# A change to a kernel

A Trainium2 kernel in raw Bass. Each change is traced through the code before it is run; then its result is given, and at the end why.

## The inputs

From the reference program:

~~~python
kernel_name = 'mk_xattn_ffn_d2_seqx_r8_51dac0'
~~~

The reference program's inputs, by name, type and shape:

~~~text
x: float32 [128, 64, 128]
ctx_1024: float32 [128, 64, 128]
L0_xattn_Wq: float32 [128, 128]
L0_xattn_bq: float32 [128]
L0_xattn_Wk: float32 [128, 128]
L0_xattn_bk: float32 [128]
L0_xattn_Wv: float32 [128, 128]
L0_xattn_bv: float32 [128]
L0_xattn_Wo: float32 [128, 128]
L0_xattn_bo: float32 [128]
L0_xattn_Wg: float32 [128, 1]
L0_xattn_ln_q_g: float32 [128]
L0_xattn_ln_q_b: float32 [128]
L0_xattn_ln_kv_g: float32 [128]
L0_xattn_ln_kv_b: float32 [128]
L0_xattn_ln_o_g: float32 [128]
L0_xattn_ln_o_b: float32 [128]
L0_ffn_w1_w: float32 [512, 128]
L0_ffn_w1_s: float32 [512]
L0_ffn_w2_w: float32 [512, 128]
L0_ffn_w2_s: float32 [512]
L0_ffn_h1_w: float32 [512, 512]
L0_ffn_h1_s: float32 [512]
L0_ffn_h2_w: float32 [512, 512]
L0_ffn_h2_s: float32 [512]
L0_ffn_w3_w: float32 [128, 512]
L0_ffn_w3_s: float32 [128]
L1_xattn_w_q: float32 [128, 128]
L1_xattn_b_q: float32 [128]
L1_xattn_w_k: float32 [128, 128]
L1_xattn_b_k: float32 [128]
L1_xattn_w_v: float32 [128, 128]
L1_xattn_b_v: float32 [128]
L1_xattn_w_o: float32 [128, 128]
L1_xattn_b_o: float32 [128]
L1_ffn_W1: float32 [128, 512]
L1_ffn_b1: float32 [512]
L1_ffn_W2: float32 [512, 128]
L1_ffn_b2: float32 [128]
~~~

## The kernel

This version passes the check below. Parts that the changes do not touch are left out, as marked.

~~~python
from contextlib import ExitStack
import concourse.bass as bass
from concourse import mybir
ALU = mybir.AluOpType
ACT = mybir.ActivationFunctionType
AX = mybir.AxisListType
F32 = mybir.dt.float32
F32R = mybir.dt.float32r
BF16 = mybir.dt.bfloat16
I32 = mybir.dt.int32
P = 128
EPS = 1e-5
# ... lines 13 to 18 left out
UNROLL = 4
UNIT_TILES = 2
UNIT = UNIT_TILES * P
# ... lines 22 to 24 left out
def wait(eng, sem, count):
    if isinstance(count, int) and count <= 0:
        return
    eng.wait_ge(sem, count)
def span(i, width):
    return slice(i * width, (i + 1) * width) if isinstance(i, int) else bass.ds(i * width, width)
class Steps:
    def __init__(self, total, lead, lag, unroll):
        self.total, self.first, self.last, self.unroll = total, -lead, total + lag, unroll
# ... lines 34 to 43 left out
    def on(self, i):
        return not isinstance(i, int) or 0 <= i < self.total
CHUNK_TILES = 4
CHUNK = CHUNK_TILES * P
class Front:
    def __init__(self, nc, ctx, name, slots):
        def sb(part, shape, dt=F32):
            return ctx.enter_context(nc.sbuf_tensor(f"{name}_{part}", shape, dt))
        def sem(part):
            return ctx.enter_context(nc.semaphore(f"{name}_{part}"))
# ... lines 54 to 57 left out
        self.rstd = sb("rstd", [P, slots, CHUNK_TILES])
        self.normed = sb("normed", [P, slots, CHUNK_TILES, P])
# ... lines 60 to 68 left out
def front_measure(nc, t, front, dve, i, s, chunk=None):
    chunk = i if chunk is None else chunk
    for k in range(CHUNK_TILES):
        last = nc.vector.bn_stats(front.stats[:, s, k, :], t.x[:, span(chunk * CHUNK_TILES + k, P)])
# ... lines 73 to 77 left out
        last = nc.vector.bn_aggr(front.moments[:, s, k, :], front.stats[:, s, k, :])
    last.then_inc(front.stats_chain, 1)
def front_spread(nc, t, front, dve, i, s):
    dve.wait_ge(front.stats_chain, 2 * i + 2)
    wait(dve, front.rstd_ready, i + 1 - front.slots)
    nc.vector.tensor_scalar(front.spread[:, s, :], front.moments[:, s, :, 1], EPS, None, ALU.add).then_inc(front.spread_ready, 1)
def front_power(nc, t, front, pool, i, s):
    pool.wait_ge(front.spread_ready, i + 1)
    wait(pool, front.norm_ready, i + 1 - front.slots)
    nc.gpsimd.tensor_tensor(front.rstd[:, s, :], front.spread[:, s, :], t.minus_half[:, 0:CHUNK_TILES],
                            ALU.pow).then_inc(front.rstd_ready, 1)
def front_normalise(nc, t, front, dve, i, s, chunk=None):
# ... lines 90 to 92 left out
    for k in range(CHUNK_TILES):
        last = nc.vector.tensor_scalar(front.normed[:, s, k, :], t.x[:, span(chunk * CHUNK_TILES + k, P)],
                                       front.moments[:, s, k, 0:1], front.rstd[:, s, k:k + 1], ALU.subtract, ALU.mult)
    last.then_inc(front.norm_ready, 1)
def front_turn_in(nc, t, front, pe, i, s, bank, own_bank=False):
# ... lines 98 to 100 left out
    for k in range(CHUNK_TILES):
        last = nc.tensor.transpose(bank[:, k * P:(k + 1) * P], front.normed[:, s, k, :], t.ident[:, :])
# ... lines 103 to 107 left out
def front_split_in(nc, t, front, dve, i, s, bank):
    dve.wait_ge(front.x_hi_ready, i + 1)
    nc.vector.tensor_tensor(front.x_lo[:, s, :], bank, front.x_hi[:, s, :].bitcast(F32), ALU.subtract).then_inc(front.x_lo_ready, 1)
# ... lines 111 to 118 left out
               {2 * n + 6: FF0_GROUPS + n for n in range(FF_GROUPS - FF0_GROUPS)})
LOAD_AHEAD = 4
EARLY_UNITS = 3
# ... lines 122 to 127 stand in the diff
    return (i + 3) % Q_SLOTS
def k_slot(i):
    return Q_SLOTS + i % K_SLOTS
class Opening:
# ... lines 132 to 138 stand in the diff
        self.cols_loaded = sem("cols_loaded")
        self.l0_loaded = sem("l0_loaded")
        self.l1_loaded = sem("l1_loaded")
# ... lines 142 to 146 left out
        self.bias_done = sem("bias_done")
# ... lines 148 to 155 left out
    first, last = (t.load_steps + [X_EARLY])[n:n + 2]
    eng.dma_start(t.x[:, first * P:last * P], t.x_in[:, first * P:last * P]).then_inc(t.tiles_loaded[n], 16)
def open_scalar(nc, t, a, op, act):
# ... lines 159 to 162 left out
    act.dma_start(t.rows[:, :, :].rearrange("p n d -> p (n d)"),
                  a["rows"].rearrange("(a n) -> a n", a=1).to_broadcast([P, 4 * P])).then_inc(op.l1_loaded, 16)
# ... lines 165 to 171 left out
    clear_values(nc, t, op, slice(FIRST_SLOTS, UNROLL))
# ... lines 173 to 185 left out
def split_weights_lo(nc, t, op, dve, layer, j):
    early, late = splits(layer, j)
    for g in (*early, *late):
        dve.wait_ge(op.hi_taken, g + 1)
        nc.vector.tensor_tensor(t.w_lo[:, g, :], t.w_raw[:, g, :], t.w_hi[:, g, :].bitcast(F32), ALU.subtract).then_inc(op.lo_taken, 1)
# ... lines 191 to 200 left out
def open_gpsimd(nc, t, op, pool):
    nc.gpsimd.memset(t.ident[:, :], 0.0).then_inc(op.zeros_ready, 1)
# ... lines 203 to 206 left out
    nc.gpsimd.affine_select(out=t.ident[:, :], in_=t.ident[:, :], compare_op=ALU.not_equal, fill=1.0,
# ... lines 208 to 212 left out
        last = engine.memset(t.v_by_head[b * SEQ:(b + 1) * SEQ, slots, :, c0:c0 + 1], 1.0)
    return last
def clear_operands(nc, t, op, slots):
    for part in slots:
        wide = t.qk_sets[:, part, :, :].rearrange("p s m u -> p (s m u)").rearrange("p (a n) -> p a n", n=512)
        last = nc.scalar.activation(wide, t.blank[:, :].unsqueeze(1).to_broadcast([P, (part.stop - part.start) * SETS * UNIT // 512, 512]), ACT.Copy)
    last.then_inc(op.slots_cleared, 1)
def clear_values(nc, t, op, slots):
    wide = t.v_by_head[:, slots, :, :].rearrange("p s h c -> p s (h c)")
    width = UNIT_TILES * HEADS * PAIR_COLS
    for s in range(FIRST_SLOTS):
        last = nc.scalar.activation(wide[:, s, :].rearrange("p (a n) -> p a n", n=512),
                                    t.blank[:, :].unsqueeze(1).to_broadcast([P, width // 512, 512]), ACT.Copy)
    last.then_inc(op.slots_cleared, 1)
def open_tensor(nc, t, op, pe):
# ... lines 228 to 230 left out
    pe.wait_ge(op.chain, op.WIDENED)
    for n, (weight, col) in enumerate(((0, "ln_q_b"), (1, "ln_kv_b"), (2, "ln_kv_b"))):
        nc.tensor.matmul(op.ps[:, n:n + 1], t.wa[:, 0, weight, :], t.cols[:, c[col]:c[col] + 1], start=True, stop=True)
# ... lines 234 to 239 stand in the diff
def open_value_rows(nc, t, op, pe):
    pe.wait_ge(op.chain, op.VALUE_WIDE)
    pe.wait_ge(op.l1_loaded, 32)
    for n in range(2):
        last = nc.tensor.matmul(op.ps[:, span(n, P)], op.wide[:, n, :], t.wa[:, n, 3, :], start=True, stop=True)
    last.then_inc(op.bias_done, 1)
def open_counts(nc, t, op, dve):
    dve.wait_ge(op.ident_ready, 1)
    row_of = t.ident[:, :].rearrange("p (g c e) -> p g c e", g=GROUPS, c=4)
    for b in range(PER_TILE):
        nc.vector.tensor_reduce(out=op.piece_row[:, b:b + 1], in_=row_of[:, :, 0:PARTS, b], op=ALU.add, axis=AX.XY)
    nc.vector.tensor_copy(t.ident_16[:, :], t.ident[:, :]).then_inc(op.chain, 1)
def open_values(nc, t, op, dve):
    dve.wait_ge(op.cols_loaded, 16)
    ln_q_b = t.cols[:, COLS["ln_q_b"]:COLS["ln_q_b"] + 1]
    nc.vector.tensor_copy(op.wide[:, 2, :], ln_q_b.to_broadcast([P, P])).then_inc(op.chain, 1)
def open_weights(nc, t, op, dve):
    c = {name: t.cols[:, n:n + 1] for name, n in COLS.items()}
    s = float(HEAD_DIM) ** -0.5
    nc.vector.tensor_tensor(t.gate_col[:, :], c["Wg"], c["ln_q_g"], ALU.mult)
    nc.vector.tensor_copy(t.qk_bias[:, 1, 1:2], c["b_k"])
    nc.vector.memset(t.v_by_head[:, 0:FIRST_SLOTS, :, :], 0.0).then_inc(op.chain, 1)
    dve.wait_ge(op.bias_done, 1)
    nc.vector.tensor_tensor(op.sums[:, 0:1], op.ps[:, 0:1], c["bq"], ALU.add)
    nc.vector.tensor_tensor(t.qk_bias[:, 0, 1:2], op.ps[:, 1:2], c["bk"], ALU.add)
    nc.vector.tensor_tensor(op.sums[:, 1:2], op.ps[:, 2:3], c["bv"], ALU.add)
    nc.vector.tensor_scalar(t.gate_nb[:, :], op.ps[:, 3:4], -1.0, None, ALU.mult).then_inc(op.chain, 1)
    nc.vector.tensor_scalar(t.wa[:, 0, 0, :], t.wa[:, 0, 0, :], c["ln_q_g"], s, ALU.mult, ALU.mult)
# ... lines 268 to 273 stand in the diff
    value_ones(nc.vector, t, slice(0, FIRST_SLOTS))
    for b in range(PER_TILE):
        nc.vector.tensor_scalar(t.halves[:, b, :], op.piece_row[:, b:b + 1].to_broadcast([P, SEQ]), -1.0, None, ALU.mult)
    nc.vector.tensor_copy(op.wide[:, 0, :], op.sums[:, 1:2].to_broadcast([P, P]))
    nc.vector.tensor_copy(op.wide[:, 1, :], b_v.to_broadcast([P, P])).then_inc(op.chain, 1)
# ... lines 279 to 285 stand in the diff
def attention(nc, block, t, a, layer, front):
    gated = layer == 0
    T = t.tiles
    N = T // UNIT_TILES
    wq, wk, wv, wo = (t.wa[:, layer, n, :] for n in range(4))
    NORMS = 2 if gated else 1
    POWERS = 3 if gated else 1
# ... lines 293 to 295 left out
    CLOSING = 10
    TURNED, CTX, QKT = 3, 5, 5
# ... lines 298 to 301 left out
    def on(i):
        return 0 <= i < N
    def upto(count):
        return min(count, N)
    def landed(i, slots, copies):
        return 16 * copies * (i // slots + 1)
    with ExitStack() as ctx:
        def sb(name, shape, dt=F32):
            return ctx.enter_context(nc.sbuf_tensor(f"{name}{layer}", shape, dt))
        def psum(name, n=1):
            return ctx.enter_context(nc.psum_tensor(f"{name}{layer}", [P, 512 * n], F32))
        def sem(name):
            return ctx.enter_context(nc.semaphore(f"{name}{layer}"))
        stats = sb("stats", [P, UNROLL, NORMS, UNIT_TILES, 6])
        moments = sb("moments", [P, UNROLL, NORMS, UNIT_TILES, 2])
        if not gated:
            spread = sb("spread", [P, UNROLL, POWERS, UNIT_TILES])
            rstd = sb("rstd", [P, UNROLL, POWERS, UNIT_TILES])
        top = sb("top", [P, 2, 2, HEADS])
        if not gated:
            turned = sb("turned", [P, TURNED, NORMS, UNIT])
            ctx_in = sb("ctx_in", [P, CTX, UNIT_TILES, P])
            qk_t = sb("qk_t", [P, QKT, 2, UNIT])
# ... lines 325 to 327 left out
        if gated:
            ctx_in = sb("ctx_in", [P, CTX, UNIT_TILES, P])
            turned = sb("turned", [P, TURNED, NORMS, UNIT])
        normed = sb("normed", [P, 2, NORMS, UNIT_TILES, P])
        if gated:
            qk_t = sb("qk_t", [P, QKT, 2, UNIT])
        qk_sets, shift = t.qk_sets, t.shift
        rest = sb("rest", [P, GROUPS, 2 * SETS])
        pieces = sb("pieces", [P, 2, P], BF16)
        prob_t = sb("prob_t", [P, 2, GROUPS, UNIT_TILES, SETS, SEQ])
        av = sb("av", [P, GROUPS, P])
# ... lines 339 to 344 stand in the diff
            y_stats = sb("y_stats", [P, 2, UNIT_TILES, 6])
            y_moments = sb("y_moments", [P, UNROLL, UNIT_TILES, 2])
            y_gain = sb("y_gain", [P, 2, UNIT_TILES, P])
            spread = sb("spread", [P, UNROLL, POWERS, UNIT_TILES])
            rstd = sb("rstd", [P, UNROLL, POWERS, UNIT_TILES])
        ps_w = t.ps_w
        ps_av = psum("ps_av")
        ps_mid = psum("ps_mid")
# ... lines 353 to 359 left out
        normed_ready = sem("normed_ready")
# ... lines 361 to 364 left out
        qk_landed = [sem(f"qk_landed{s}_") for s in range(UNROLL)]
# ... lines 366 to 382 left out
        y_done = sem("y_done")
        y_taken = sem("y_taken")
        biased = sem("biased")
# ... lines 386 to 391 stand in the diff
            y_chain = sem("y_chain")
            y_spread_ready = sem("y_spread_ready")
            y_gain_ready = sem("y_gain_ready")
            y_scaled = sem("y_scaled")
            x_done = sem("x_done")
# ... lines 397 to 402 left out
        def scatter(queue, i, sets):
            s = i % UNROLL
# ... lines 405 to 409 left out
        def tensor_parts(pe):
            def project(i):
                if not gated:
                    wait(pe, ctx_landed[i % CTX], landed(i, CTX, 1))
                from_ctx = turned[:, i % TURNED, 1, :] if gated else ctx_in[:, i % CTX, :, :].rearrange("p k d -> p (k d)")
# ... lines 415 to 422 stand in the diff
                i = turned_unit
                if on(i):
                    wait(pe, shift_landed[i % 2], landed(i, 2, PER_TILE))
                    wait(pe, top_ready, 2 * min(i + 2, N - 1) + turned_half + 1)
                    wait(pe, exp_done, 2 * (i - 1) + turned_half + 1)
                    for b in range(PER_TILE):
                        for g in (2 * turned_half, 2 * turned_half + 1):
                            rows = slice(32 * g, 32 * (g + 1))
                            nc.tensor.matmul(ps_w[b * SEQ:(b + 1) * SEQ, g * 512:(g + 1) * 512], t.halves[rows, b, :],
                                             shift[rows, i % 2, :], start=True, stop=False)
                if on(unit):
                    wait(pe, qk_landed[unit % UNROLL], landed(unit, UNROLL, SETS))
# ... lines 435 to 437 left out
                for k in range(UNIT_TILES):
                    for b in range(PER_TILE):
                        at = slice((PER_TILE * k + b) * SEQ, (PER_TILE * k + b + 1) * SEQ)
                        for g in range(GROUPS):
                            rows = slice(32 * g, 32 * (g + 1))
# ... lines 443 to 453 left out
            def turn_in(i, j):
                if on(i) and i >= READY:
                    pe.wait_ge(normed_ready, i + 1 - READY)
# ... lines 457 to 460 left out
                    wait(pe, pieces_taken, upto(j + 1))
                    for n in range(NORMS):
                        for k in range(UNIT_TILES):
                            last = nc.tensor.transpose(ps_turn[:, (2 * n + k) * P:(2 * n + k + 1) * P],
                                                       normed[:, i % 2, n, k, :], t.ident[:, :])
                    last.then_inc(in_t_done, 1)
            def first_products(outputs):
                pe.wait_ge(front.x_lo_ready, 1)
                pe.wait_ge(exp_done, 2 * N)
                for o in outputs:
                    if o == 3:
                        pe.wait_ge(front.x_lo_ready, 2)
                    cols = slice(o * P, (o + 1) * P)
# ... lines 474 to 482 left out
            def step(j):
# ... lines 484 to 488 left out
                if on(i):
# ... lines 490 to 493 left out
                    for k in range(UNIT_TILES):
                        for g in range(GROUPS):
                            for c in range(SETS):
                                last = nc.tensor.matmul(ps_av[PAIR_COLS * c:PAIR_COLS * (c + 1), g * P + k * SEQ:g * P + (k + 1) * SEQ],
                                                        t.v_by_head[:, i % UNROLL, k * HEADS + g * SETS + c, :],
# ... lines 499 to 501 left out
                if on(i):
                    pe.wait_ge(heads_ready, i + 1)
                    wait(pe, turned_taken, upto(j + 3))
                    wait(pe, pieces_taken, upto(j))
                    for b in range(PER_TILE):
                        last = nc.tensor.transpose(ps_turn[:, b * P:(b + 1) * P], heads_out[:, b, :], t.ident[:, :])
# ... lines 508 to 518 left out
                if on(i):
                    pe.wait_ge(top_split, 4 * i + 4)
                    wait(pe, turned_taken, upto(j + 3))
# ... lines 522 to 525 left out
                if on(i):
                    pe.wait_ge(av_taken, i + 1)
                    for g in range(GROUPS):
                        last = nc.tensor.transpose(ps_av[:, g * P:(g + 1) * P], av[:, g, :], t.ident[:, :])
# ... lines 530 to 538 left out
                    last.then_inc(y_done, 1)
                i = j + 1
                if on(i):
# ... lines 542 to 552 stand in the diff
                if j >= 0:
                    turn_in(j + 3, j)
                if j == N + 2:
# ... lines 556 to 559 left out
            def run():
                if gated:
                    open_tensor(nc, t, op, pe)
                for j in range(-5, N + 5):
# ... lines 564 to 566 left out
                    if gated and j == N + 2:
                        pe.wait_ge(lo_largest, 2)
                        nc.tensor.transpose(ps_mid[0:1, 0:P], t.lo_none[:, :], t.ident[:, :]).then_inc(lo_row_ready, 1)
# ... lines 570 to 583 left out
        def _(act):
            def exps(i, half):
                wait(act, shifted_done, 2 * i + half + 1)
                wait(act, pv_done, i - 1)
                nc.scalar.activation(prob_t[:, i % 2, 2 * half:2 * half + 2, :, :, :].rearrange("p g k m q -> p (g k m q)"),
                                     bank_pair(half), ACT.Exp).then_inc(exp_done, 1)
            def take_qk(i):
                if on(i):
                    act.wait_ge(qk_done, i + 1)
                    wait(act, shifted_done, 2 * (i - QKT + 1))
                    for n in range(2):
                        last = nc.scalar.activation(qk_t[:, i % QKT, n, :], ps_mid[:, n * UNIT:(n + 1) * UNIT], ACT.Identity,
                                                    bias=t.qk_bias[:, layer, n:n + 1])
                    last.then_inc(qk_taken, 1)
            def take_turned(i):
                if on(i):
                    if i >= READY:
                        act.wait_ge(in_t_done, i + 1 - READY)
# ... lines 602 to 609 stand in the diff
                if on(j - 2):
                    exps(j - 2, 0)
                i = j - 3
# ... lines 613 to 617 left out
                if on(i):
                    act.wait_ge(heads_t_done, i + 1)
                    wait(act, y_done, i)
                    nc.scalar.activation(out_t[:, :].rearrange("p (k b q) -> p b k q", k=UNIT_TILES, b=PER_TILE),
                                         ps_turn[:, 0:UNIT].rearrange("p (b k q) -> p b k q", k=UNIT_TILES, b=PER_TILE),
# ... lines 623 to 626 left out
                if gated and on(i) and i >= EARLY_UNITS:
                    act.wait_ge(ctx_bias_ready, i + 1 - EARLY_UNITS)
                    wait(act, in_t_done, i - 1)
                    wait(act, normed_ready, EARLY_UNITS)
                    for k in range(UNIT_TILES):
                        last = nc.scalar.activation(normed[:, i % 2, 1, k, :], ctx_in[:, i % CTX, k, :], ACT.Identity,
                                                    scale=rstd[:, i % UNROLL, 1, k:k + 1], bias=ctx_bias[:, i % UNROLL, k:k + 1])
# ... lines 634 to 639 left out
                if gated and j == -1:
                    clear_operands(nc, t, op, (slice(0, FIRST_OPERANDS.start), slice(FIRST_OPERANDS.stop, Q_SLOTS + K_SLOTS)))
# ... lines 642 to 649 left out
                if gated and on(i):
                    act.wait_ge(gate_exp_ready, i + 1)
                    nc.scalar.activation(gate_sq[:, span(i, UNIT_TILES)], gate_exp[:, span(i, UNIT_TILES)], ACT.Square,
                                         bias=t.one[:, 0:1]).then_inc(gate_sq_ready, 1)
                i = j + 1
                if on(i):
# ... lines 656 to 661 left out
                    for b in range(PER_TILE):
                        rows = slice(b * SEQ, (b + 1) * SEQ)
                        last = nc.scalar.activation(t.v_by_head[rows, i % UNROLL, :, b * HEAD_DIM:(b + 1) * HEAD_DIM],
                                                    ps_mid[rows, 0:UNIT].rearrange("p (m d) -> p m d", d=HEAD_DIM), ACT.Copy)
# ... lines 666 to 672 stand in the diff
                if gated and j in LO_STEPS:
                    act.wait_ge(op.lo_taken, FF0_GROUPS)
                    if j == N - 6:
# ... lines 676 to 678 left out
                    for n in LO_STEPS[j]:
                        wait(act, lo_summed, n)
                        nc.scalar.activation(spare, lows[:, n * 704:(n + 1) * 704], ACT.Abs, accum_out=t.lo_sum[:, n:n + 1]).then_inc(lo_summed, 1)
# ... lines 682 to 687 left out
            else:
                t.gated_scalar(act, take_turned, take_qk)
                nc.scalar.activation(t.one_exp[:, :], t.one[:, :], ACT.Exp)
# ... lines 691 to 693 left out
        def _(pool):
            def step(j):
                i = j + 4
                if on(i) and i >= EARLY_UNITS:
                    s = i % UNROLL
                    pool.wait_ge(rstd_ready, i + 1 - READY)
# ... lines 700 to 705 stand in the diff
                    last.then_inc(normed_ready, 1)
                i = j + 5
                closing = i - CLOSING
                if gated and on(closing) and not on(i):
                    s = i % UNROLL
                    pool.wait_ge(y_spread_ready, closing + 1)
                    nc.gpsimd.tensor_tensor(rstd[:, s, 2, :], spread[:, s, 2, :], t.minus_half[:, 0:UNIT_TILES],
                                            ALU.pow).then_inc(rstd_ready, 1)
                if on(i) and i >= READY:
                    s = i % UNROLL
                    pool.wait_ge(moments_ready, i + 1 - READY)
                    wait(pool, normed_ready, i - 3 - READY)
                    if gated:
                        wait(pool, ctx_normed, i - 3 - EARLY_UNITS)
                    if gated:
                        nc.gpsimd.tensor_scalar(spread[:, s, 0, :], moments[:, s, 0, :, 1], 1.0 + EPS, EPS * EPS, ALU.mult, ALU.add)
                        nc.gpsimd.tensor_scalar(spread[:, s, 1, :], moments[:, s, 1, :, 1], 1.0, EPS, ALU.mult, ALU.add).then_inc(pool_chain, 1)
                    else:
                        nc.gpsimd.tensor_scalar(spread[:, s, 0, :], moments[:, s, 0, :, 1], 1.0, EPS, ALU.mult, ALU.add).then_inc(pool_chain, 1)
# ... lines 725 to 727 left out
                    powers = slice(0, POWERS if on(closing) else NORMS)
                    nc.gpsimd.tensor_tensor(rstd[:, s, powers, :], spread[:, s, powers, :],
                                            t.minus_half[:, 0:UNIT_TILES].unsqueeze(1).to_broadcast([P, powers.stop, UNIT_TILES]),
                                            ALU.pow).then_inc(rstd_ready, 1)
                    if gated and i >= EARLY_UNITS:
                        pool.wait_ge(rstd_ready, i + 1)
                        for k in range(UNIT_TILES):
                            last = nc.gpsimd.tensor_scalar(ctx_bias[:, s, k:k + 1], moments[:, s, 1, k, 0:1], rstd[:, s, 1, k:k + 1], -1.0,
                                                           ALU.mult, ALU.mult)
# ... lines 737 to 739 left out
                if on(j):
                    wait(pool, normed_ready, j + 1 - READY)
                    rows = t.x[:, span(j, UNIT)].rearrange("p (k d) -> p k d", d=P)
                    nc.gpsimd.tensor_tensor(rows, rows, closing_row.unsqueeze(1).to_broadcast([P, UNIT_TILES, P]), ALU.add).then_inc(biased, 1)
# ... lines 744 to 755 stand in the diff
                if j == N:
                    for n in range(1 if gated else 2):
                        front_power(nc, t, front, pool, n, n)
# ... lines 759 to 765 left out
        def _(dve):
# ... lines 767 to 775 left out
            def top_rest(i):
                dve.wait_ge(top_split, 4 * i + 1)
                nc.vector.scalar_tensor_tensor(out=rest[:, :, :], in0=top_parts[:, i % 2, :, 0, :], scalar=-1.0,
                                               in1=top_rows(i), op0=ALU.mult, op1=ALU.add).then_inc(top_split, 1)
            def top_middle(i):
                dve.wait_ge(top_split, 4 * i + 2)
                nc.vector.tensor_copy(top_parts[:, i % 2, :, 1::2, :],
                                      rest[:, :, :].unsqueeze(2).to_broadcast([P, GROUPS, 2, 2 * SETS])).then_inc(top_split, 1)
            def top_low(i):
                dve.wait_ge(top_split, 4 * i + 3)
                nc.vector.scalar_tensor_tensor(out=top_parts[:, i % 2, :, 2, :], in0=top_parts[:, i % 2, :, 1, :], scalar=-1.0,
                                               in1=rest[:, :, :], op0=ALU.mult, op1=ALU.add).then_inc(top_split, 1)
            def take_stats(i):
                wait(dve, normed_ready, i - 3 - READY)
                for n in range(NORMS):
                    for k in range(UNIT_TILES):
                        src = ctx_in[:, i % CTX, k, :] if n else t.x[:, span(i * UNIT_TILES + k, P)]
                        last = nc.vector.bn_stats(stats[:, i % UNROLL, n, k, :], src)
                last.then_inc(stats_chain, 1)
            def take_moments(i):
                dve.wait_ge(stats_chain, i + 1 - READY)
                for n in range(NORMS):
                    for k in range(UNIT_TILES):
                        last = nc.vector.bn_aggr(moments[:, i % UNROLL, n, k, :], stats[:, i % UNROLL, n, k, :])
                last.then_inc(moments_ready, 1)
            def normalise(i):
                dve.wait_ge(rstd_ready, i + 1 - READY)
                wait(dve, in_t_done, i - 1 - READY)
                for n in range(NORMS):
                    for k in range(UNIT_TILES):
                        src = ctx_in[:, i % CTX, k, :] if n else t.x[:, span(i * UNIT_TILES + k, P)]
                        last = nc.vector.tensor_scalar(normed[:, i % 2, n, k, :], src, moments[:, i % UNROLL, n, k, 0:1],
                                                       rstd[:, i % UNROLL, n, k:k + 1], ALU.subtract, ALU.mult)
                last.then_inc(normed_ready, 1)
# ... lines 810 to 817 left out
            def close_heads(i):
                if on(i):
                    dve.wait_ge(rden_ready, i + 1)
                    wait(dve, heads_t_done, i)
                    nc.vector.tensor_tensor(heads_out[:, :, :].rearrange("p b (h d) -> p h b d", d=HEAD_DIM),
                                            sums[:, :, 0:PER_TILE * HEAD_DIM].rearrange("p h (b d) -> p h b d", d=HEAD_DIM),
                                            rden[:, :, :].unsqueeze(3).to_broadcast([P, HEADS, PER_TILE, HEAD_DIM]),
                                            ALU.mult).then_inc(heads_ready, 1)
            def step(j):
                if on(j) and j >= SCORED:
                    highest(j, 1)
                if on(j):
                    dve.wait_ge(top_ready, 2 * j + 2)
                    top_high(j)
# ... lines 832 to 837 stand in the diff
                if on(j):
                    top_rest(j)
                if gated and on(i):
                    dve.wait_ge(y_chain, 2 * i + 2)
                    dve.wait_ge(gate_sq_ready, i + 1)
                    wait(dve, rstd_ready, i + CLOSING - UNROLL + 1)
                    nc.vector.scalar_tensor_tensor(out=spread[:, (i + CLOSING) % UNROLL, 2, :], in0=gate_sq[:, span(i, UNIT_TILES)], scalar=EPS,
                                                   in1=y_moments[:, i % UNROLL, :, 1], op0=ALU.mult, op1=ALU.add).then_inc(y_spread_ready, 1)
# ... lines 846 to 856 left out
                    take_stats(i)
                if on(j):
                    if gated:
# ... lines 860 to 873 stand in the diff
                if not gated and on(j):
                    top_low(j)
                if on(j + 1) and j + 1 >= SCORED:
# ... lines 877 to 882 left out
                    close_heads(j - 3)
                i = j - 4
                if on(i):
# ... lines 886 to 892 stand in the diff
                        dve.wait_ge(biased, i + 1)
                        nc.vector.tensor_tensor(t.x[:, span(i, UNIT)], ps_y[:, 0:UNIT], t.x[:, span(i, UNIT)], ALU.add).then_inc(y_taken, 1)
                if gated:
                    close_heads(j - 3)
                i = j - 4
                if gated and on(i):
                    dve.wait_ge(y_taken, i + 1)
                    wait(dve, y_chain, 2 * i)
                    for k in range(UNIT_TILES):
                        last = nc.vector.bn_stats(y_stats[:, i % 2, k, :], y[:, i % UNROLL, k, :])
                    last.then_inc(y_chain, 1)
                if j == N:
                    wait(dve, x_done if gated else y_taken, 2 if gated else 4)
# ... lines 906 to 917 left out
                if gated and j == N + 2:
                    dve.wait_ge(lo_row_ready, 1)
                    nc.vector.tensor_reduce(out=t.lo_bits_row[:, :], in_=ps_mid[0:1, 0:P], op=ALU.min, axis=AX.X).then_inc(lo_largest, 1)
                if j == N + 2:
                    front_split_in(nc, t, front, dve, 0, 0, ps_w[:, 0:CHUNK])
                    following = 1 if gated else 2
                    wait(dve, x_done if gated else y_taken, 2 * following + 2)
# ... lines 925 to 928 left out
                    front_split_in(nc, t, front, dve, 1, 1, ps_w[:, 3 * CHUNK:4 * CHUNK])
                if not gated and j == N + 4:
                    front_normalise(nc, t, front, dve, 2, 0)
# ... lines 932 to 937 stand in the diff
                        value_ones(nc.vector, t, slice(FIRST_SLOTS, UNROLL)).then_inc(op.chain, 1)
                    if j == 1:
# ... lines 940 to 945 left out
            else:
                t.gated_vector(dve, measure, normalise, highest)
# ... lines 948 to 953 stand in the diff
        @block.sync
        def _(sp):
            def load_ctx(i):
# ... lines 957 to 959 left out
                if gated:
                    wait(sp, normed_ready, i + 1 - CTX)
                    wait(sp, ctx_normed, i + 1 - CTX - EARLY_UNITS)
                    sp.dma_start(ctx_in[:, s, :, :].rearrange("p k d -> p (k d)"), t.ctx_in[:, span(i, UNIT)]).then_inc(ctx_landed[s], 16)
                else:
                    wait(sp, v_done, i + 1 - CTX)
                    wait(sp, qk_done, i + 1 - CTX)
                    sp.dma_start(ctx_in[:, s, :, :].rearrange("p k d -> p (k d)"),
                                 t.ctx_t[:, span(i, UNIT)]).then_inc(ctx_landed[s], 16)
            def step(j):
# ... lines 970 to 972 left out
                if on(i):
                    s = i % UNROLL
# ... lines 975 to 1001 left out
def gated_feed_forward(nc, block, t, front):
    N = t.tiles // CHUNK_TILES
    steps = Steps(N, lead=2, lag=2, unroll=1)
    on = steps.on
# ... lines 1006 to 1016 left out
    with ExitStack() as ctx:
        def sb(name, shape, dt=F32):
            return ctx.enter_context(nc.sbuf_tensor(f"g_{name}", shape, dt))
        def psum(name, n=1):
            return ctx.enter_context(nc.psum_tensor(f"g_{name}", [P, 512 * n], F32))
        def sem(name):
            return ctx.enter_context(nc.semaphore(f"g_{name}"))
# ... lines 1024 to 1041 left out
        x_done = sem("x_done")
# ... lines 1043 to 1046 left out
        def tensor_program(pe, with_lo, project, first_scores):
            def w(g, cols):
                return t.w_hi[:, g, cols], t.w_lo[:, g, cols] if with_lo else None
            def up(i, outputs):
# ... lines 1051 to 1053 left out
                for o in outputs:
                    wait(pe, *((act_ready[0], 4 * i), (act_ready[1], 4 * i - 2),
                               (act_ready[1], 4 * i), (act_ready[0], 4 * i + 1))[o])
                    for g in range(2):
                        last = split_products(nc, bank(pair(o) + g), *w(g, slice(o * P, (o + 1) * P)),
# ... lines 1059 to 1083 left out
            def down(i):
# ... lines 1085 to 1089 left out
                wait(pe, x_done, i)
# ... lines 1091 to 1195 left out
        def vector_program(dve, measure, normalise, highest):
            def split_lo(i, level, o):
                wait(dve, hi_ready[level], 4 * i + o + 1)
                nc.vector.tensor_tensor(h_lo[level][:, o, :], h[:, o % 2, :], h_hi[level][:, o, :].bitcast(F32),
                                        ALU.subtract).then_inc(lo_ready[level], 1)
            def product_stage(i):
                if not on(i):
                    return
                for o in range(4):
                    wait(dve, silu_ready, 4 * i + o + 1)
                    wait(dve, *((lo_ready[0], 4 * i + o - 1) if o > 1 else (lo_ready[1], 4 * i)))
                    nc.vector.scalar_tensor_tensor(out=h[:, o % 2, :], in0=bank(pair(o) + 1), scalar=t.s[:, 1, o:o + 1],
                                                   in1=silu[:, o % 2, :], op0=ALU.mult, op1=ALU.mult).then_inc(act_ready[0], 1)
# ... lines 1209 to 1211 left out
            def residual(i):
                if on(i):
                    dve.wait_ge(back_done, i + 1)
                    nc.vector.tensor_tensor(t.x[:, span(i, CHUNK)], ps_out[:, :], t.x[:, span(i, CHUNK)], ALU.add).then_inc(x_done, 1)
# ... lines 1216 to 1255 left out
def plain_feed_forward(nc, block, t, front):
    N = t.tiles // CHUNK_TILES
    steps = Steps(N, lead=3, lag=3, unroll=2)
    on = steps.on
# ... lines 1260 to 1265 left out
    with ExitStack() as ctx:
        def sb(name, shape, dt=F32):
            return ctx.enter_context(nc.sbuf_tensor(f"p_{name}", shape, dt))
        def psum(name, n=1):
            return ctx.enter_context(nc.psum_tensor(f"p_{name}", [P, 512 * n], F32))
        def sem(name):
            return ctx.enter_context(nc.semaphore(f"p_{name}"))
# ... lines 1273 to 1275 left out
        ps = t.ps_w
# ... lines 1277 to 1286 left out
        x_done = sem("x_done")
# ... lines 1288 to 1292 left out
        def tensor_program(pe):
            def turn_back(i, s):
                if not on(i):
                    return
                if not final(i):
                    pe.wait_ge(out_taken, i + 1)
                    wait(pe, x_done, i)
# ... lines 1300 to 1303 left out
                for n in range(2):
                    pe.wait_ge(out_taken, i + 1 + n)
                    if n == 0:
                        pe.wait_ge(x_done, i)
# ... lines 1308 to 1341 left out
        def _(act):
            def step(j, u):
                i, s = j - 2, u
                if on(i):
                    act.wait_ge(out_done, i + 1)
                    wait(act, back_done, i - 1)
                    for part in (slice(0, UNIT), slice(UNIT, CHUNK)) if final(i) else (slice(0, CHUNK),):
# ... lines 1349 to 1351 left out
                for o in range(5):
                    if on(j) and o < 4:
                        wait(act, up_done, 4 * j + o + 1)
                        wait(act, lo_ready, 4 * j + o - 3)
                        nc.scalar.activation(h[:, o, :], bank(ps, o), ACT.Relu, bias=t.b1[:, o:o + 1]).then_inc(h_ready, 1)
# ... lines 1357 to 1369 left out
        def _(dve):
            def split_lo(i, s, o):
                wait(dve, hi_ready, 4 * i + o + 1)
                nc.vector.tensor_tensor(h_lo[:, s, o, :], h[:, o, :], h_hi[:, s, o, :].bitcast(F32),
                                        ALU.subtract).then_inc(lo_ready, 1)
            def step(j, u):
                i, s = j - 3, 1 - u
                if final(i):
                    for n in range(2):
                        rows = t.x[:, i * CHUNK + n * UNIT:i * CHUNK + (n + 1) * UNIT]
                        dve.wait_ge(back_done, i + 1 + n)
                        nc.vector.tensor_tensor(rows, last_half(n)[:, 0:UNIT], rows, ALU.add).then_inc(x_done, 1)
                elif on(i):
                    dve.wait_ge(back_done, i + 1)
                    nc.vector.tensor_tensor(t.x[:, span(i, CHUNK)], ps_back[:, :], t.x[:, span(i, CHUNK)], ALU.add).then_inc(x_done, 1)
# ... lines 1385 to 1405 left out
        def _(sp):
            with sp.Fori(0, N - 1) as i:
                sp.wait_ge(x_done, i + 1)
                sp.dma_start(t.out[:, bass.ds(i * CHUNK, CHUNK)], t.x[:, bass.ds(i * CHUNK, CHUNK)]).then_inc(stored, 16)
            for n in range(2):
                half = slice((N - 1) * CHUNK + n * UNIT, (N - 1) * CHUNK + (n + 1) * UNIT)
                sp.wait_ge(x_done, N + n)
# ... lines 1413 to 1416 left out
def two_layer_xattn_ffn(nc, a, out):
    with ExitStack() as ctx:
        def sb(name, shape, dt=F32):
            return ctx.enter_context(nc.sbuf_tensor(name, shape, dt))
# ... lines 1421 to 1428 left out
        t.ident = sb("ident", [P, P])
# ... lines 1430 to 1435 left out
        t.qk_sets = sb("qk_sets", [P, Q_SLOTS + K_SLOTS, SETS, UNIT])
        t.shift = sb("shift", [P, 2, GROUPS * P], BF16)
        t.v_by_head = sb("v_by_head", [P, UNROLL, UNIT_TILES * HEADS, PAIR_COLS])
        t.wa = sb("wa", [P, 2, 4, P])
        t.qk_bias = sb("qk_bias", [P, 2, 2])
        t.ps_w = ctx.enter_context(nc.psum_tensor("ps_w", [P, 512 * GROUPS], F32))
        t.ps_turn = ctx.enter_context(nc.psum_tensor("ps_turn", [P, 512], F32))
# ... lines 1443 to 1448 stand in the diff
            t.w_raw = raw
        t.w_lo = sb("w_lo", [P, FF_GROUPS, 512], F32R)
# ... lines 1451 to 1480 left out
def kernel(**inputs):
# ... lines 1482 to 1503 left out
    laid_out = {
# ... lines 1505 to 1508 left out
        "rows": np.concatenate(of("L0_xattn", "bo") + of("L1_xattn", "b_o") + of("L0_xattn", "ln_o_g", "ln_o_b")),
# ... lines 1510 to 1523 left out
~~~

## The check

Each version is built for the chip and then run in the instruction-level simulator with its race detector on. The run must end, and the outputs must be finite and agree with the reference within bounds. A version can fail by a data race, a semaphore race, a deadlock, NaN or inf, wrong values, a read of memory that it has not written, or a refusal by the build. The simulator fills memory that was never written with NaN and refuses most reads of bytes that still belong to an earlier tile.

## Change 1, to the kernel above

~~~diff
--- before.py
+++ after.py
@@ -122,6 +122,7 @@
 FILL = ({(-3, 0): 4, (-2, 0): 2, (-1, 0): 2, (-1, 1): 10, (0, 1): 4, (1, 0): 2, (1, 1): 4},
         {(0, 0): 2, (1, 0): 2, (1, 1): 6})
 FIRST_SLOTS = 2
+GATE_ROW = slice(2 * P, 3 * P)
 Q_SLOTS, K_SLOTS = 5, 3
 FIRST_OPERANDS = slice(3, 7)
 def q_slot(i):
@@ -132,7 +133,7 @@
     def __init__(self, nc, ctx, outer, scratch, ps):
         def sem(part):
             return outer.enter_context(nc.semaphore(f"open_{part}"))
-        self.wide = scratch[:, 0:3, :]
+        self.wide = scratch[:, 0:4, :]
         self.ps = ps
         self.piece_row = ctx.enter_context(nc.sbuf_tensor("piece_row", [P, PER_TILE], F32))
         self.sums = ctx.enter_context(nc.sbuf_tensor("open_sums", [P, 2], F32))
@@ -234,6 +235,7 @@
     nc.tensor.matmul(op.ps[:, 3:4], op.wide[:, 2, :], t.cols[:, c["Wg"]:c["Wg"] + 1], start=True, stop=True).then_inc(op.bias_done, 1)
     pe.wait_ge(op.chain, op.SCALED)
     pe.wait_ge(op.ident_ready, 1)
+    nc.tensor.matmul(op.ps[:, GATE_ROW], op.wide[:, 3, :], t.ident[:, :], start=True, stop=True).then_inc(op.bias_done, 1)
 def keep_streaming(nc, t, out, count):
     for _ in range(count):
         nc.tensor.matmul(out, t.blank[:, 0:P], t.blank[:, :], start=True, stop=True)
@@ -268,6 +270,7 @@
     nc.vector.tensor_scalar(t.wa[:, 0, 1, :], t.wa[:, 0, 1, :], c["ln_kv_g"], None, ALU.mult)
     nc.vector.tensor_scalar(t.wa[:, 0, 2, :], t.wa[:, 0, 2, :], c["ln_kv_g"], None, ALU.mult)
     dve.wait_ge(op.chain, op.BIASED)
+    nc.vector.tensor_copy(op.wide[:, 3, :], t.gate_col[:, :].to_broadcast([P, P]))
     nc.vector.tensor_scalar(t.qk_bias[:, 0, 0:1], op.sums[:, 0:1], s, None, ALU.mult).then_inc(op.chain, 1)
 def open_wide(nc, t, op, dve):
     b_v = t.cols[:, COLS["b_v"]:COLS["b_v"] + 1]
@@ -279,7 +282,7 @@
 def open_rows(nc, t, op, dve):
     s = float(HEAD_DIM) ** -0.5
     dve.wait_ge(op.l1_loaded, 32)
-    dve.wait_ge(op.bias_done, 2)
+    dve.wait_ge(op.bias_done, 3)
     nc.vector.tensor_scalar(t.wa[:, 1, 0, :], t.wa[:, 1, 0, :], s, None, ALU.mult)
     for n in range(2):
         nc.vector.tensor_tensor(t.rows[:, n, :], t.rows[:, n, :], op.ps[:, span(n, P)], ALU.add)
@@ -339,6 +342,8 @@
         out_t = sb("out_t", [P, UNIT])
         if gated:
             gate_exp = sb("gate_exp", [P, T])
+            gate = sb("gate", [P, UNROLL, UNIT_TILES])
+            gate_terms = sb("gate_terms", [P, UNIT_TILES, P], BF16)
             ctx_bias = sb("ctx_bias", [P, UNROLL, UNIT_TILES])
             gate_sq = sb("gate_sq", [P, T])
             y = sb("y", [P, UNROLL, UNIT_TILES, P])
@@ -386,6 +391,7 @@
         if gated:
             ctx_bias_ready = sem("ctx_bias_ready")
             ctx_normed = sem("ctx_normed")
+            gate_row_ready = sem("gate_row_ready")
             gate_done = sem("gate_done")
             gate_exp_ready = sem("gate_exp_ready")
             gate_sq_ready = sem("gate_sq_ready")
@@ -415,8 +421,6 @@
                 pe.wait_ge(turned_taken, i + 1)
                 wait(pe, qk_taken, i)
                 wait(pe, v_taken, upto(i - 1))
-                if gated:
-                    wait(pe, gate_exp_ready, upto(i - 1))
                 nc.tensor.matmul(ps_mid[:, 0:UNIT], wq, turned[:, i % TURNED, 0, :], start=True, stop=True)
                 nc.tensor.matmul(ps_mid[:, UNIT:2 * UNIT], wk, from_ctx, start=True, stop=True).then_inc(qk_done, 1)
             def half_step(turned_unit, turned_half, unit, half):
@@ -542,11 +546,6 @@
                     from_ctx = turned[:, i % TURNED, 1, :] if gated else ctx_in[:, i % CTX, :, :].rearrange("p k d -> p (k d)")
                     pe.wait_ge(turned_taken, i + 1)
                     wait(pe, qk_taken, upto(j + 3))
-                    if gated:
-                        for k in range(UNIT_TILES):
-                            last = nc.tensor.matmul(ps_mid[:, UNIT + k:UNIT + k + 1], turned[:, i % TURNED, 0, k * P:(k + 1) * P],
-                                                    t.gate_col[:, :], start=True, stop=True)
-                        last.then_inc(gate_done, 1)
                     for k in range(UNIT_TILES):
                         last = nc.tensor.matmul(ps_mid[:, k * P:(k + 1) * P], from_ctx[:, k * P:(k + 1) * P], wv, start=True, stop=True)
                     last.then_inc(v_done, 1)
@@ -602,8 +601,6 @@
                     at = 0 if i >= READY else i * UNIT
                     wait(act, qk_done, i + 1 - TURNED)
                     wait(act, v_done, i + 1 - TURNED)
-                    if gated:
-                        wait(act, gate_done, i + 1 - TURNED)
                     nc.scalar.activation(turned[:, i % TURNED, :, :].rearrange("p n k -> p (n k)"), ps_turn[:, at:at + NORMS * UNIT],
                                          ACT.Copy).then_inc(turned_taken, 1)
             def step(j):
@@ -666,7 +663,7 @@
                     last.then_inc(v_taken, 1)
                     if gated:
                         act.wait_ge(gate_done, i + 1)
-                        nc.scalar.activation(gate_exp[:, span(i, UNIT_TILES)], ps_mid[:, UNIT:UNIT + UNIT_TILES], ACT.Exp,
+                        nc.scalar.activation(gate_exp[:, span(i, UNIT_TILES)], gate[:, i % UNROLL, :], ACT.Exp,
                                              scale=-1.0, bias=t.gate_nb[:, 0:1]).then_inc(gate_exp_ready, 1)
                 if j >= 0:
                     take_turned(j + 3)
@@ -700,6 +697,8 @@
                     if i == EARLY_UNITS:
                         pool.wait_ge(normed_ready, EARLY_UNITS - READY)
                     wait(pool, in_t_done, i - 1 - READY)
+                    if gated:
+                        wait(pool, gate_done, i - 1)
                     for k in range(UNIT_TILES):
                         last = nc.gpsimd.tensor_scalar(normed[:, i % 2, 0, k, :], t.x[:, span(i * UNIT_TILES + k, P)], moments[:, s, 0, k, 0:1],
                                                        rstd[:, s, 0, k:k + 1], ALU.subtract, ALU.mult)
@@ -744,12 +743,15 @@
                 i = j - 5
                 if gated and on(i):
                     pool.wait_ge(rstd_ready, i + CLOSING + 1)
-                    pool.wait_ge(y_gain_ready, i + 1)
+                    wait(pool, x_done, i - 1)
                     for k in range(UNIT_TILES):
-                        last = nc.gpsimd.tensor_scalar(y_gain[:, i % 2, k, :], y_gain[:, i % 2, k, :], rstd[:, (i + CLOSING) % UNROLL, 2, k:k + 1], 0.0,
-                                                       ALU.mult, ALU.add)
+                        last = nc.gpsimd.tensor_scalar(y_gain[:, i % 2, k, :], y[:, i % UNROLL, k, :], y_moments[:, i % UNROLL, k, 0:1],
+                                                       rstd[:, (i + CLOSING) % UNROLL, 2, k:k + 1], ALU.subtract, ALU.mult)
                     last.then_inc(y_scaled, 1)
                     pool.wait_ge(y_scaled, i + 1)
+                    nc.gpsimd.tensor_tensor(y_gain[:, i % 2, :, :], y_gain[:, i % 2, :, :],
+                                            t.ln_o_g[:, :].unsqueeze(1).to_broadcast([P, UNIT_TILES, P]), ALU.mult).then_inc(y_gain_ready, 1)
+                    pool.wait_ge(y_gain_ready, i + 1)
                     pool.wait_ge(biased, i + 1)
                     nc.gpsimd.tensor_tensor(t.x[:, span(i, UNIT)], y_gain[:, i % 2, :, :].rearrange("p k d -> p (k d)"),
                                             t.x[:, span(i, UNIT)], ALU.add).then_inc(x_done, 1)
@@ -832,6 +834,7 @@
                 i = j - 5
                 if gated and on(i):
                     dve.wait_ge(y_chain, 2 * i + 1)
+                    wait(dve, y_scaled, i + 1 - UNROLL)
                     for k in range(UNIT_TILES):
                         last = nc.vector.bn_aggr(y_moments[:, i % UNROLL, k, :], y_stats[:, i % 2, k, :])
                     last.then_inc(y_chain, 1)
@@ -860,14 +863,6 @@
                         top_low(j)
                     else:
                         top_middle(j)
-                i = j - 5
-                if gated and on(i):
-                    wait(dve, x_done, i - 1)
-                    for k in range(UNIT_TILES):
-                        last = nc.vector.scalar_tensor_tensor(out=y_gain[:, i % 2, k, :], in0=y[:, i % UNROLL, k, :],
-                                                              scalar=y_moments[:, i % UNROLL, k, 0:1],
-                                                              in1=t.ln_o_g[:, :], op0=ALU.subtract, op1=ALU.mult)
-                    last.then_inc(y_gain_ready, 1)
                 i = j + 5
                 if on(i) and i >= MEASURED:
                     take_moments(i)
@@ -886,7 +881,7 @@
                     dve.wait_ge(y_done, i + 1)
                     if gated:
                         ys = ps_y[:, 0:UNIT].rearrange("p (k d) -> p k d", d=P)
-                        wait(dve, y_gain_ready, i - 3)
+                        wait(dve, y_scaled, i - 3)
                         nc.vector.tensor_tensor(y[:, i % UNROLL, :, :], ys, t.bias_row[:, 0, :].unsqueeze(1).to_broadcast([P, UNIT_TILES, P]),
                                                 ALU.add).then_inc(y_taken, 1)
                     else:
@@ -932,6 +927,15 @@
                 if max(READY, NORMALISED) <= j + 4 < EARLY_UNITS:
                     normalise(j + 4)
                 split_weights_lo(nc, t, t.opening, dve, layer, j)
+                i = j + 3
+                if gated and on(i):
+                    dve.wait_ge(normed_ready, i + 1)
+                    wait(dve, gate_exp_ready, i + 1 - UNROLL)
+                    wait(dve, gate_done, i)
+                    for k in range(UNIT_TILES):
+                        last = nc.vector.scalar_tensor_tensor(out=gate_terms[:, k, :], in0=normed[:, i % 2, 0, k, :], scalar=1.0, in1=t.gate_row[:, :],
+                                                              op0=ALU.mult, op1=ALU.mult, accum_out=gate[:, i % UNROLL, k:k + 1])
+                    last.then_inc(gate_done, 1)
                 if gated:
                     if j == 0:
                         dve.wait_ge(op.slots_cleared, op.LATE_VALUES)
@@ -948,6 +952,10 @@
             for j in range(-5, N + 3 if gated else N + 5):
                 if gated and j == -4:
                     open_weights(nc, t, op, dve)
+                if gated and j == -3:
+                    dve.wait_ge(op.bias_done, 2)
+                    nc.vector.tensor_copy(t.gate_row[:, :], op.ps[:, GATE_ROW]).then_inc(gate_row_ready, 1)
+                    dve.wait_ge(gate_row_ready, 1)
                 if gated and j == -1:
                     open_wide(nc, t, op, dve)
                 step(j)
@@ -1443,6 +1451,7 @@
         t.rows = sb("rows", [P, 4, P])
         t.bias_row, t.ln_o_g, t.ln_o_b = t.rows[:, 0:2, :], t.rows[:, 2, :], t.rows[:, 3, :]
         t.gate_col = sb("gate_col", [P, 1])
+        t.gate_row = sb("gate_row", [P, P])
         t.gate_nb = sb("gate_nb", [P, 1])
         t.w_hi = sb("w_hi", [P, FF_GROUPS, 512], F32R)
         with nc.sbuf_tensor("w_raw", [P, FF_GROUPS, 512], F32) as raw:
~~~

### Trace

1. The hunks in order.
- `GATE_ROW` names columns 256:384 of `op.ps`, and `op.wide` grows from three to four slots of `scratch`.
- PE gains a matmul into `op.ps[:, GATE_ROW]` with `bias_done` +1. DVE gains a copy of `gate_col` into `op.wide[:, 3, :]`. `open_rows` waits for 3 instead of 2.
- New SBUF: `gate` [P,4,2], `gate_terms` [P,2,128] BF16, `gate_row` [P,128]. New semaphore `gate_row_ready`.
- The PE gate matmuls into `ps_mid` go, with the wait on `gate_exp_ready` in `project` and the wait on `gate_done` in `take_turned`.
- ACT's gate Exp reads `gate[:, i % UNROLL, :]`. Pool's normalise gains `wait(pool, gate_done, i - 1)`.
- `y_gain` moves from DVE to Pool in two instructions. `y_moments` and `y` reuse now wait on `y_scaled`.
- DVE gains a gate dot product per unit, and at j = -3 a copy of the PSUM row to `gate_row`.

2. `bias_done` counts. The Wg matmul gives 1, the new matmul gives 2, and `open_value_rows` gives 3. `open_weights` waits for 1, the j = -3 block for 2, `open_rows` for 3. PE issues all three in that order, and its matmuls complete in program order. Each wait names its producer.

3. Are the operands of the new matmul ready? `gate_col` is written by DVE at the head of `open_weights`, ahead of instructions that increment `op.chain`. `dve.wait_ge(op.chain, op.BIASED)` stands before the copy to `op.wide[:, 3, :]`. The next DVE instruction increments the chain, and PE waits for `op.SCALED` and `op.ident_ready`. The result is out[m, n] = sum over k of gate_col[k]·ident[k, n] = gate_col[n], which puts the gate weights in every row. The output is 128 fp32 columns, 512 bytes, at bytes 1024 to 1536 of a bank. `start=True` clears bits only, and no group stays open there.

4. Can PE hit that bank while DVE copies the row at j = -3? `open_value_rows` writes columns 0:256 of the same bank, but waits for `VALUE_WIDE`, whose increment comes from `open_wide` at j = -1, after the copy in DVE order. Which tensor `op.ps` is, and where `keep_streaming` writes, are left out. No printed line shows a collision. The extent of `scratch` is left out too; slot 3 is last read before `bias_done` 2.

5. `gate_row`: the copy increments `gate_row_ready`, and `dve.wait_ge(gate_row_ready, 1)` follows before any gate product. The same-engine read after write, which the Trainium skill (VectorE: DVE Perf Modes) says needs more than the drain, is covered.

6. The gate product waits `normed_ready, i + 1`, without `- READY`. Is the count reachable? Other gated-only lines also omit it: `wait(act, normed_ready, EARLY_UNITS)` and `pool.wait_ge(rstd_ready, i + 1)`, which agrees with READY = 0 when gated; the constant itself is left out. Unit 0 is normalised at DVE j = -4 and its gate runs at j = -3. Unit 1 is normalised at -3, gate at -2. Unit 2 is normalised at -2, gate at -1. Unit 3 comes from Pool at its step -1, and its gate is at DVE j = 0. The last, i = N-1 at j = N-4, waits for N of N.

7. Deadlock between Pool and DVE. DVE at step j waits for unit j+3, made at Pool step j-1. That Pool unit waits `gate_done` ≥ j+2, so unit j+1, produced at DVE step j-2. Its earlier Pool work at step j-2 needs DVE's `y_spread_ready` and moments of step j-2. DVE also waits for `gate_exp_ready` ≥ j, meaning unit j-1, which ACT does at step j-2. ACT there waits for `gate_done` of unit j-1, made at DVE step j-4. Every edge points backwards in steps.

8. Reuse of `normed`. Pool unit 3 rewrites slot 1 and waits `gate_done` ≥ 2, so unit 1 is read. Unit 4 waits for 3, so unit 2 is read. Unit 2 is the odd case: DVE's `normalise(2)` rewrites slot 0 at j = -2, after gate(0) read it at j = -3, and `normalise` waits only for `rstd_ready` and `in_t_done`. Is that write-after-read open? Both are on DVE. The ScalarE/VectorE/GpSimdE queues are strict FIFO by the Trainium skill (PSUM — Partial Sum Buffer), and a next DVE instruction starts when the pipe empties, unless it is not held. A later writer streams behind the earlier reads in the same pipe, and only read-after-write staleness is described. Several instructions also lie between. But `take_moments(3)`, earlier in the same step, waits for `stats_chain` ≥ 4, which a `bn_stats` issued after gate(0) increments, so that read is complete before `normalise(2)` writes.

9. `gate` and `gate_terms`. `gate_terms` is rewritten each unit after `wait(dve, gate_done, i)`. `gate[:, i % 4]` is rewritten after `gate_exp_ready` ≥ i-3, so unit i-4 has been exponentiated. ACT reads after `gate_done` ≥ i+1. The accumulator output is F32; only the discarded elementwise result is BF16. The two SBUF inputs both start at partition 0. The sum over 128 columns of normed·gate_row equals the former `turned.T @ gate_col`, with the same `gate_nb` bias.

10. Removed PE work. `ps_mid` columns 256:258 no longer carry the gate. `project` overwrites the bank after `v_taken` ≥ i-1, and ACT's last read there is now the V copy. `turned` is read by the qk and v matmuls only, and both waits remain in `take_turned`. Nothing printed still expects PE to increment `gate_done`.

11. `y_gain` on Pool. `rstd_ready` ≥ i+11 follows the power whose operand DVE made with `y_spread_ready`, after `y_chain` ≥ 2i+2, so `y` and `y_moments` are complete. `wait(pool, x_done, i - 1)` frees slot i%2 from unit i-2. The scale increments `y_scaled` and Pool waits i+1; the product with `ln_o_g` increments `y_gain_ready` and Pool waits i+1; then comes the add. The value is (y - mean)·rstd·g, as before up to rounding. All operands are SBUF, legal for GpSimd. `ln_o_g` is covered through DVE's wait on `l1_loaded` 32 in `open_rows`, provided that call stands before the first closing; its call site is left out.

12. Reuse of `y` and `y_moments`. `bn_aggr` for unit i waits `y_scaled` ≥ i-3, so Pool has read unit i-4's moments. The `y` write waits for i-3 as well. For i = 4 both need unit 0, done at Pool step 5, while DVE asks at steps 9 and 8. Of DVE, Pool step 5 needs nothing later than its step-5 work. No cycle appears.

13. Space grows by 512 + 32 + 512 bytes per partition. The total cannot be formed from the printed lines.

14. No certain fault was found. The riskiest new access is DVE's read of `normed`: for Pool's writes it is closed by `wait(pool, gate_done, i - 1)`, and for `normalise(2)` by the wait on `stats_chain` in `take_moments(3)`. Second is the PSUM read at j = -3 against unseen PE streaming. The forecast is a pass, with a data race as the main alternative.

Verdict before the run: it passes the check (chance of passing: 69 in 100).

### Result

The version passed the check.

## Why change 1 passed

A near version failed with a data race:

~~~text
RaceCondition: Single-core race (core 0)
WRITE(gate_terms0) without proper synchronization with prior op WRITE(gate_terms0) which is DVE instruction #53, but this WRITE is only synchronized with DVE instructions through #41.
Prior Instruction I-6104 : DVE TensorScalarPtr wait:S[normed_ready0]>=1 out=[dt.float32@gate_terms0_set:[[128, 128], [1, 128]], dt.float32@gate0_set:[[8, 128], [1, 1]]] in=[dt.float32@normed0_set:[[1024, 128], [1, 128]], 1, dt.float32@gate_row_set:[[128, 128], [1, 128]]] op0=AluOpType.mult reverse0=False op1=AluOpType.mult reverse1=False apply_transpose=False is_tensor_scalar_addr=False is_scalar_tensor_tensor=True is_tensor_tensor_scan=False negate_second_output=False 
[cut]
~~~

From that version to this one:

~~~diff
--- before.py
+++ after.py
@@ -344,5 +344,5 @@
             gate_exp = sb("gate_exp", [P, T])
             gate = sb("gate", [P, UNROLL, UNIT_TILES])
-            gate_terms = sb("gate_terms", [P, P])
+            gate_terms = sb("gate_terms", [P, UNIT_TILES, P], BF16)
             ctx_bias = sb("ctx_bias", [P, UNROLL, UNIT_TILES])
             gate_sq = sb("gate_sq", [P, T])
@@ -932,6 +932,7 @@
                     dve.wait_ge(normed_ready, i + 1)
                     wait(dve, gate_exp_ready, i + 1 - UNROLL)
+                    wait(dve, gate_done, i)
                     for k in range(UNIT_TILES):
-                        last = nc.vector.scalar_tensor_tensor(out=gate_terms[:, :], in0=normed[:, i % 2, 0, k, :], scalar=1.0, in1=t.gate_row[:, :],
+                        last = nc.vector.scalar_tensor_tensor(out=gate_terms[:, k, :], in0=normed[:, i % 2, 0, k, :], scalar=1.0, in1=t.gate_row[:, :],
                                                               op0=ALU.mult, op1=ALU.mult, accum_out=gate[:, i % UNROLL, k:k + 1])
                     last.then_inc(gate_done, 1)
~~~

The new DVE gate product most easily breaks on an output nobody reads: `gate_terms`. The numbers leave through `accum_out=gate[...]`, yet each instruction still writes its full product.

The near version had `gate_terms = sb("gate_terms", [P, P])` and wrote `gate_terms[:, :]` for both k, and again for each later unit; between the two k of a unit there was no wait for the first product to complete. Its message names exactly that: a WRITE of `gate_terms0` against the prior WRITE, DVE #53, while DVE is synchronized only through #41. The prior instruction waits for `normed_ready0` at 1, which is unit 0. The later write is not printed; it is likely k = 1 of the same unit, which carries no wait.

Here disjoint columns keep it right. `gate_terms[:, k, :]` in a `[P, UNIT_TILES, P]` buffer gives k = 0 and k = 1 disjoint columns. `wait(dve, gate_done, i)` holds unit i's writes until unit i-1's last product has completed.

The deciding rule comes from the message: two writes of the same bytes on DVE need a completion wait or an explicit drain between them, queue order being insufficient for the checker. Chip harm of the near version is not run; the overwritten products are never read in the printed lines.

The trace in hindsight. The forecast was right. Step 9 looked at the right buffer, but only half way: `wait(dve, gate_done, i)` is cited for reuse across units, while the two writes inside one unit, kept apart by `gate_terms[:, k, :]`, are never examined, and step 14 ranks other places as riskiest.

Steps 3, 4, 6, 11 and 13 lean on left-out lines: the chain constants, the extent of `scratch`, the tensor behind `op.ps`, READY, the call of `open_rows`, the space total. The pass shows that none of these fails in the build or in the simulator. Step 8's write-after-read by `normalise(2)` raised no race there; on the chip it stays not run.

To carry over. When a reduction through `accum_out` is added on DVE, check the discarded elementwise output like any other buffer: every pair of writes to it, within the inner loop and across units, needs disjoint bytes, a completion wait or an explicit drain.
